# A change to a kernel

A Trainium2 kernel in raw Bass. Each change is traced through the code before it is run; then its result is given, and at the end why.

## The inputs

From the reference program:

~~~python
kernel_name = 'mk_recurrent_d2_jaxref_r4_1934f0'
~~~

The reference program's inputs, by name, type and shape:

~~~text
L0_attn_x: float32 [8, 512, 256]
L0_attn_w_qkv: float32 [768, 256]
L0_attn_w_out: float32 [256, 256]
L0_ffn_w_gate: int32 [768, 256]
L0_ffn_w_up: int32 [768, 256]
L0_ffn_w_down: int32 [256, 768]
L1_attn_in_proj_w: float32 [256, 768]
L1_attn_in_proj_b: float32 [768]
L1_attn_short_w: float32 [256, 1, 3]
L1_attn_short_b: float32 [256]
L1_attn_fw1: float32 [1, 64]
L1_attn_fb1: float32 [64]
L1_attn_fw2: float32 [64, 128]
L1_attn_fb2: float32 [128]
L1_attn_fw3: float32 [128, 512]
L1_attn_fb3: float32 [512]
L1_attn_out_w: float32 [256, 256]
L1_attn_out_b: float32 [256]
L1_ffn_wg1: float32 [256, 64]
L1_ffn_bg1: float32 [64]
L1_ffn_wg2: float32 [64, 40]
L1_ffn_bg2: float32 [40]
L1_ffn_We: float32 [20, 256, 256]
L1_ffn_be: float32 [20, 256]
~~~

## The kernel

This version passes the check below. Parts that the changes do not touch are left out, as marked.

~~~python
import math
import numpy as np
import concourse.bass as bass
from concourse import mybir
from contextlib import ExitStack
F32 = mybir.dt.float32
F32R = mybir.dt.float32r
F16 = mybir.dt.float16
I32 = mybir.dt.int32
U32 = mybir.dt.uint32
ALU = mybir.AluOpType
ACT = mybir.ActivationFunctionType
AX = mybir.AxisListType
P = 128
B, T, C = 8, 512, 256
NT = T // P
CC = C // P
NH, HD = 16, 16
NG, GH = 4, 4
SCALE = 1.0 / math.sqrt(HD)
# ... lines 21 to 31 left out
FQ = 512
NQ = FQ // P
# ... lines 34 to 40 left out
def at_least(eng, sem, value):
    if isinstance(value, int) and value <= 0:
        return
    eng.wait_ge(sem, value)
def program(nc, x, wqkvT, woutT, wguT, wdT, wg1, bg1, wg2, bg2, winT, bin_, short, wo2, bo2, fw1, fb1, fw2, fb2,
# ... lines 46 to 51 stand in the diff
    ctx = ExitStack()
    with ctx:
        sem = lambda name: ctx.enter_context(nc.semaphore(name))
        cursor = [-(-nc.sbuf_base // 32) * 32]
        def size(shape, dt):
            n = 2 if dt == F16 else 4
            for s in shape[1:]:
                n *= s
            return -(-n // 32) * 32
        def keep(name, shape, dt=F32):
            off = cursor[0]
            cursor[0] += size(shape, dt)
            return nc.alloc_sbuf_tensor_at(name, shape, dt, offset=off)
# ... lines 65 to 70 left out
        def at(name, shape, offset, dt=F32):
            return nc.alloc_sbuf_tensor_at(name, shape, dt, offset=offset)
        ident = keep("ident", [P, P])
# ... lines 74 to 91 left out
        before = keep("before", [P, P], F16)
# ... lines 93 to 101 left out
        Wgu_at = cursor[0]
# ... lines 103 to 105 left out
        xnT_at = cursor[0]
# ... lines 107 to 110 left out
        V_at = cursor[0]
# ... lines 112 to 152 left out
        assert 4 * T * (4 + 2 * FIRST_HALF) <= 4 * GH * 1280
# ... lines 154 to 157 left out
        assert cursor[0] <= nc.sbuf_usable_end
        cursor[0] = Wqkv_at
# ... lines 160 to 165 stand in the diff
        cursor[0] = xin_at + size([P, T], F32)
        ones = keep("ones", [P, P])
        per = keep("per", [P, 12, NE])
        peri = keep("peri", [P, 2, NE], I32)
        assert cursor[0] <= xn_at
        cursor[0] = xn_at
        spread = keep("spread", [P, 2, NBLK])
# ... lines 173 to 197 stand in the diff
        cursor[0] = s2_at + size(s2.shape, F32)
        bes = at("bes", [P, NE * C], s2_at + size([P, NT, C], F32))
        look2 = at("look2", [P, B * NT * TOPK, NE], s2_at + size([P, NT, C], F32) + size([P, NE * C], F32))
# ... lines 201 to 207 stand in the diff
        assert xn2T_at + 32 + size(xbT.shape, F32) <= early_at
        assert cursor[0] <= xn2T_at + 32
        cursor[0] = early_at
        pos = keep("pos", [P, B, NT, TOPK], U32)
# ... lines 212 to 218 stand in the diff
        cursor[0] = onehot_at
        shift = keep("shift", [P, NE])
# ... lines 221 to 223 left out
        assert cursor[0] <= rank_at
        block_expert = at("block_expert", [P, NBLK], rank_at, I32)
        Wes = at("Wes", [P, NE, CC, C], wes_at)
        assert wes_at + size(Wes.shape, F32) <= nc.sbuf_usable_end
        ramp_col = ident[:, 0:1]
        w_e = sem("w_e"); b_in = sem("b_in")
        PS = ctx.enter_context(nc.psum_tensor("PS", [P, 8, T], F32))
        def f(ap):
            return ap.bitcast(F32)
        def load_experts(sp, lo, hi):
# ... lines 234 to 243 stand in the diff
            for q_ in (2 * part, 2 * part + 1):
                for kc in range(2):
                    last = pe.matmul(PS[:, bank + 2 * half + part, C * (q_ % 2):C * (q_ % 2) + C],
                                     Fwd[:, kc, P * q_:P * q_ + P], src[:, 2 * half + kc, :],
                                     start=kc == 0, stop=kc == 1)
            last.then_inc(done, 1)
        ND = 20
        def x2_of(b, m):
            return s2[:, NT * b + 2 * m:NT * b + 2 * m + 2, :].rearrange("p t c -> p (t c)")
        def products(pe, out, lhs, rhs, chunks, stop=True):
            for c in range(chunks):
# ... lines 255 to 280 stand in the diff
            pe.wait_ge(U["dstep"], ND * b + 6)
            at_least(pe, U["o_sb"], 2 * b)
            for m in range(CC):
                products(pe, PS[:, 6 + m, :], lambda c: Z[:, 0, c, P * m:P * m + P], lambda c: Inv[:, c, :], NQ,
                         stop=False)
        def back_mixed(pe, b):
            pe.wait_ge(U["dstep"], ND * (b + 1))
            for m in range(CC):
                for c in range(NQ):
                    last = pe.matmul(PS[:, 6 + m, T // 2:T], Z[:, 1, c, P * m:P * m + P], Inv[:, c, 0:T // 2],
                                     start=False, stop=c == NQ - 1, skip_group_check=True)
# ... lines 292 to 357 stand in the diff
            t = [tmp[:, n, :] for n in range(4)]
            q = [tmq[:, n, :] for n in range(4)]
            if part == 0:
                dve.wait_ge(U["vf_sb"], 4 * b + 2)
                at_least(dve, U["dstep"], ND * b)
                mul(t[0], re(0), tb(HA, 0))
                mul(t[1], im(0), tb(HB, 0))
                mul(t[2], re(0), tb(HB, 0))
# ... lines 366 to 376 left out
            if part == 3:
                mul(q[3], im(0), tb(HN, 1))
                dve.wait_ge(U["vf_sb"], 4 * b + 4)
# ... lines 380 to 387 left out
            if part == 5:
# ... lines 389 to 391 left out
                step(dve.tensor_tensor(t[2], t[2], t[3], ALU.add))
            if part == 6:
                done(17)
                step(dve.tensor_tensor(flat(Z[:, 1, 0:2, :]), q[0], t[0], ALU.add))
                done(18)
                step(dve.tensor_tensor(flat(Z[:, 1, 2:4, :]), q[2], t[2], ALU.add))
        FILTER_PARTS = 7
# ... lines 399 to 409 stand in the diff
            for n in range(2):
                dve.wait_ge(U["s_ps"], 2 * b + n + 1)
# ... lines 412 to 432 stand in the diff
            @block.sync
            def _(sp):
# ... lines 435 to 437 left out
                sp.dma_start(ident[:, :], ident_c).then_inc(w_in, 16)
# ... lines 439 to 442 left out
                sp.dma_start(bg2b[:, :], bg2.partition_broadcast(P)).then_inc(w_in, 16)
                sp.dma_start(ramp[:, :], ramp_c.partition_broadcast(P)).then_inc(w_in, 16)
# ... lines 445 to 447 left out
            def _(pool):
# ... lines 449 to 453 left out
                pool.affine_select(out=before[:, :], in_=ones16[:, :], compare_op=ALU.is_gt, fill=0.0, base=0,
                                   pattern=[[1, P]], channel_multiplier=-1)
                pool.affine_select(out=mask16[:, :], in_=mask16[:, :], compare_op=ALU.is_ge, fill=MASK, base=0,
                                   pattern=[[-1, P]], channel_multiplier=1).then_inc(w_ms, 1)
# ... lines 458 to 461 left out
            def _(act):
# ... lines 463 to 465 left out
                act.activation(ident16[:, :], ident[:, :], ACT.Copy).then_inc(w_done, 1)
# ... lines 467 to 480 left out
        S = {n: sem("s_" + n) for n in names.split()}
# ... lines 482 to 501 left out
        S["mhi"] = sem("s_mhi")
        S["stack_in"] = [sem(f"s_stack_in{g}") for g in range(NG)]
        S["spilt"] = [sem(f"s_spilt{m}") for m in range(2)]
# ... lines 505 to 508 left out
        def route_step(dve, b, n, ins, wait=True):
            ins.then_inc(S["step"], 1)
            if wait:
                dve.wait_ge(S["step"], ROUTE_STEPS * b + n)
        def ranks(dve, b, bank, part):
            if part == 0:
                dve.wait_ge(S["counted"], b + 1)
                within = PS[:, bank, 0:NE * NT].rearrange("p (t e) -> p t e", t=NT)
                route_step(dve, b, 12, dve.tensor_tensor(
                    rank[:, :, :], within, next_row[:, :].unsqueeze(1).to_broadcast([P, NT, NE]), ALU.add))
                for k in range(TOPK):
                    route_step(dve, b, 13 + k, dve.tensor_tensor(
                        onehot[:, k, :, :], onehot[:, k, :, :], rank[:, :, :], ALU.mult), wait=k > 0)
                dve.tensor_tensor(next_row[:, :], next_row[:, :], PS[:, bank, NE * NT:NE * NT + NE], ALU.add
                                  ).then_inc(S["counts_in"], 1)
            if part == 1:
                for k in range(TOPK):
                    route_step(dve, b, 15 + k, dve.tensor_reduce(
                        out=posf[:, :, k], in_=onehot[:, k, :, :], op=ALU.add, axis=AX.X), wait=k > 0)
                dve.wait_ge(S["counts_in"], b + 1)
                dve.tensor_copy(rows_now[:, :, :], posf[:, :, :])
                dve.tensor_copy(row_in[:, bass.ds(b, 1), :, :].rearrange("p o t k -> p (o t) k"), posf[:, :, :]
                                ).then_inc(S["ranked"], 1)
                dve.wait_ge(S["ranked"], b + 1)
# ... lines 533 to 537 left out
        with nc.Block() as block:
            @block.sync
            def _(sp):
# ... lines 541 to 543 left out
                def spill(b):
                    for g in range(NG):
                        at_least(sp, S["stack_in"][g], STACKED * b)
                    for m, (src, n) in enumerate(((qhl, 0), (khl, 1), (qhl, 0), (khl, 1))):
                        sp.wait_ge(S["qk_lo"], 4 * b + m + 1)
                        sp.dma_start(qk_parts[n, m // 2], f(src[:, m // 2, :, :])).then_inc(S["spilt"][m // 2], 16)
# ... lines 550 to 568 left out
                def store_T(b):
                    sp.wait_ge(S["xn2T_sb"], b + 1)
                    sp.dma_start(xn2T_parts[b], xn2T[:, :, :]).then_inc(S["xn2T_out"], 16)
                def load_res(b):
                    sp.dma_start(xres[:, :, :], x[b].rearrange("(t p) d -> p t d", p=P)).then_inc(S["xres_in"], 16)
# ... lines 574 to 579 stand in the diff
                def load_filter():
                    sp.wait_ge(S["qk_ps"], 4 * B)
                    sp.wait_ge(S["v_ps"], 2 * B)
                    for dst, src in ((fw1s[:, :], fw1), (posr[:, :], pos_c), (fb1c[:, :], fb1), (fw2s[:, :], fw2),
# ... lines 584 to 598 stand in the diff
                def sequence(b, first=False, last=False, ahead=True):
# ... lines 600 to 614 left out
                    for g in range(NG + 1):
                        if g < NG:
                            rows_of_maxima(b, g)
                        if g > 0 and not last:
# ... lines 619 to 624 stand in the diff
                    stack(0, g)
# ... lines 626 to 640 left out
                sp.dma_start(bes[:, :], be.partition_broadcast(P)).then_inc(b_in, 16)
                sp.wait_ge(S["xn2T_out"], 16 * B)
                sp.wait_ge(S["spare_clear"], 16)
                sp.wait_ge(U["wo_in"], 16)
                sp.wait_ge(U["inv_in"], 16)
            @block.tensor
            def _(pe):
# ... lines 648 to 711 left out
                def down(b, first):
                    for t in range(NT):
# ... lines 714 to 720 left out
                        for i in range(NF):
# ... lines 722 to 727 left out
                            for part in (HI, LO):
                                ins = pe.matmul(PS[:, t // 2, C * (t % 2):C * (t % 2) + C],
# ... lines 730 to 753 left out
                def counts(b, bank):
                    pe.wait_ge(S["cnt"], b + 1)
                    of = lambda t, n: cnt[:, t:t + n, :].rearrange("p t e -> p (t e)")
                    pe.matmul(PS[:, bank, 0:NE * NT], before[:, :], of(0, NT), start=True, stop=False, skip_group_check=True)
                    for t in range(1, NT + 1):
                        last = pe.matmul(PS[:, bank, NE * t:NE * NT + NE], ones16[:, :], of(0, NT + 1 - t),
                                         start=False, stop=t == NT, skip_group_check=True)
                    last.then_inc(S["counted"], 1)
# ... lines 762 to 937 left out
                sequence(0, first=True)
# ... lines 939 to 955 stand in the diff
                    last = pe.matmul(PS[:, 4, 128 * n:128 * n + NBLK], ones[:, :], spread[:, n, :], start=True, stop=True)
                last.then_inc(r_ps, 1)
            @block.scalar
            def _(act):
# ... lines 960 to 963 left out
                def split_qk(b):
                    for m in range(4):
# ... lines 966 to 969 left out
                        dst = khl if m % 2 else qhl
                        act.activation(dst[:, m // 2, HI, :], PS[:, m % 2, :], ACT.Copy).then_inc(S["qk_hi"], 1)
# ... lines 972 to 994 left out
                def gate_of_output(b, first, last):
                    if not first and not last:
                        split_x(b + 1)
                    for n in range(2):
# ... lines 999 to 1003 left out
                        act.activation(G[:, 2 * n:2 * n + 2, :].rearrange("p t e -> p (t e)"), PS[:, n, :],
                                       ACT.Silu, scale=QSCALE).then_inc(S["g_sb"], 1)
# ... lines 1006 to 1011 left out
                def route_hidden(b):
                    act.wait_ge(S["hg_ps"], b + 1)
                    act.activation(hgT[:, :], PS[:, 7, :], ACT.Gelu, bias=bg1c[:, 0:1]).then_inc(S["hg_sb"], 1)
# ... lines 1015 to 1017 left out
                def exps(b, g, j):
# ... lines 1019 to 1024 left out
                    for n, width in enumerate(WIDTH):
                        act.wait_ge(S["st_ps"], 48 * b + 3 * hd + n + 1)
                        act.activation(PT[:, g % 2, j, 512 * n:512 * n + width], PS[:, 4 + n, 0:width], ACT.Exp,
                                       scale=SCALE).then_inc(S["exped"], 1)
                def keep_heads(b, g):
                    act.wait_ge(S["pv"], NG * b + g + 1)
                    if g == 0:
                        for half in S["spilt"]:
                            act.wait_ge(half, 32 * up_to(b + 2))
# ... lines 1034 to 1048 left out
                def filter_hidden():
                    act.wait_ge(f_ps, 1)
                    act.activation(h1s[:, :], PS[0:64, 0, :], ACT.Gelu, bias=fb1c[:, 0:1]).then_inc(f_sb, 1)
                    act.wait_ge(f_ps, 2)
                    act.activation(h2s[:, :], PS[:, 1, :], ACT.Gelu, bias=fb2c[:, 0:1]).then_inc(f_sb, 1)
                def filter_spectrum():
                    for half in range(2):
                        act.wait_ge(f_ps, 4 + 2 * half)
# ... lines 1057 to 1060 left out
                        act.wait_ge(f_ps, 5 + 2 * half)
# ... lines 1062 to 1068 left out
                def sequence(b, first=False, last=False):
# ... lines 1070 to 1081 left out
                    if not last:
                        hidden(b + 1, 0)
# ... lines 1084 to 1090 stand in the diff
                        hidden(b + 1, 2)
                split_x(0)
# ... lines 1093 to 1096 left out
                keep_v(0)
                sequence(0, first=True)
# ... lines 1099 to 1114 stand in the diff
                NORM_X1 = (xres, stats2, mv2, veps2, rstd2, xn2, "ln2_var", "ln2_std", "ln2_done")
                def norm_stats(b, norm):
                    src, st, _, _, _, _, var_sem, _, _ = norm
# ... lines 1118 to 1121 left out
                    for t in range(NT):
                        last = dve.bn_stats(st[:, t, :], src[:, t, :])
                    last.then_inc(S[var_sem], 1)
                def norm_variance(b, norm):
# ... lines 1126 to 1132 left out
                    dve.tensor_scalar(ve[:, :], m_[:, :, 1], EPS, None, ALU.add).then_inc(S[var_sem], 1)
                def norm_rows(b, norm):
                    src, _, m_, _, rs, dst, _, std_sem, done_sem = norm
# ... lines 1136 to 1138 left out
                    for t in range(NT):
                        dve.tensor_scalar(dst[:, t, :], src[:, t, :], m_[:, t, 0:1], rs[:, t:t + 1],
                                          ALU.subtract, ALU.mult).then_inc(S[done_sem], 1)
# ... lines 1142 to 1149 left out
                def split_qk(b, tiles):
                    for m in tiles:
                        dve.wait_ge(S["qk_hi"], 4 * b + m + 1)
                        dst = khl if m % 2 else qhl
                        dve.tensor_tensor(dst[:, m // 2, LO, :], PS[:, m % 2, :], f(dst[:, m // 2, HI, :]),
                                          ALU.subtract).then_inc(S["qk_lo"], 1)
                def gated(b, i):
                    dve.wait_ge(S["gu_ps"], 2 * NF * b + 2 * i + 2)
                    dve.wait_ge(S["silu_sb"], NF * b + i + 1)
                    if i >= 2:
                        dve.wait_ge(S["h_hi"], NF * b + i - 1)
                        dve.wait_ge(S["h_lo"], (NF - 1) * b + i - 1)
                    dve.scalar_tensor_tensor(out=h32[:, i % 2, :], in0=PS[:, BANK[i] + 1, :], scalar=QSCALE,
                                             in1=sil[:, i % 2, :], op0=ALU.mult, op1=ALU.mult
                                             ).then_inc(S["h32_sb"], 1)
# ... lines 1165 to 1177 left out
                def route_choice(b, part):
# ... lines 1179 to 1197 left out
                    if part == 3:
                        for k in range(TOPK):
                            route_step(dve, b, 10 + k, dve.tensor_tensor(
                                onehot[:, k, :, :], ramp[:, 0:NE].unsqueeze(1).to_broadcast([P, NT, NE]),
                                chf[:, :, k].unsqueeze(2).to_broadcast([P, NT, NE]), ALU.is_equal), wait=k > 0)
# ... lines 1203 to 1319 left out
                def block_tables():
                    made = [0]
                    def step(ins):
                        made[0] += 1
                        ins.then_inc(r_dve, 1)
# ... lines 1325 to 1369 left out
                for i in range(EARLY):
                    gated(0, i)
                sequence(0, first=True)
                with dve.Fori(1, B - 2) as b:
                    sequence(b)
# ... lines 1375 to 1386 stand in the diff
                def power(b, ve, rs, var_sem, std_sem):
                    pool.wait_ge(S[var_sem], 3 * b + 3)
# ... lines 1389 to 1393 left out
                def masks(b, ahead):
                    for g in range(NG):
                        if g == NG - 1 and ahead:
                            power(b + 2, veps, rstd, "ln_var", "ln_std")
                        for j in range(GH):
                            pool.wait_ge(S["exped"], 48 * b + 3 * (GH * g + j + 1))
                            pool.tensor_tensor(idle_p[:, GH * g + j:GH * g + j + 1], neghalf[:, 0:1],
                                               neghalf[:, 0:1], ALU.mult)
                            p = PT[:, g % 2, j, :]
                            first = p[:, 0:1024].rearrange("p (a k) -> p a k", a=2)[:, :, 0:P]
                            second = p[:, 896:896 + 2 * P].rearrange("p (a k) -> p a k", a=2)
                            for blocks in (first, second):
# ... lines 1406 to 1411 stand in the diff
                    if not first:
# ... lines 1413 to 1422 stand in the diff
                        pool.wait_ge(S["spare_clear"], 16)
                        pool.wait_ge(S["ranked"], b)
                        pool.wait_ge(S["ln2_done"], NT * b)
                        pool.tensor_tensor(idle_v[:, 1:2], neghalf[:, 0:1], neghalf[:, 0:1], ALU.mult)
# ... lines 1427 to 1452 left out
        xb_in = [sem(f"xb_in{h_}") for h_ in range(AHEAD // HALF)]
        yb_out = [sem(f"yb_out{h_}") for h_ in range(2)]
        transposed = sem("e_tr_of")
        NI = NBLK // RING
        POS_PARTS = 8
        def pos_in_blocks(dve, part):
            def step(n, ins):
                ins.then_inc(U["look"], 1)
                dve.wait_ge(U["look"], n)
            flat = lambda ap: ap.rearrange("p b t k -> p (b t k)")
# ... lines 1463 to 1476 left out
            else:
                rows = flat(row_in[:, :, :, :])
# ... lines 1479 to 1486 left out
        def load_block(sp, block, after=0):
# ... lines 1488 to 1491 left out
        W = {n: sem("e_" + n + "_of") for n in "xT out kept".split()}
# ... lines 1493 to 1496 left out
        with nc.Block() as block:
            @block.sync
            def _(sp):
                sp.wait_ge(S["sent"], 128 * B)
                for n in range(NBLK):
                    load_block(sp, n, after=n - AHEAD + 1)
                    if n == AHEAD:
                        sp.dma_start(bo2b[:, :], bo2.partition_broadcast(P)).then_inc(U["wo_in"], 16)
                sp.wait_ge(U["wo_in"], 32)
                for h_ in range(2):
                    sp.wait_ge(yb_out[h_], 16 * NI)
            @block.tensor
            def _(pe):
                def transposes(i, u):
                    n = RING * i + u
                    if n % HALF == 0:
                        pe.wait_ge(xb_in[n % AHEAD // HALF], 16 * HALF * (n // AHEAD + 1))
                    at_least(pe, W["xT"], RING * i + u - HALF + 1)
                    for c in range(CC):
                        last = pe.transpose(PS[:, u % HALF, P * c:P * c + P], xb[:, n % AHEAD, P * c:P * c + P],
                                            ident[:, :])
                    last.then_inc(transposed, 1)
                def expert_of(block):
                    return pe.value_load(block_expert[0:1, bass.ds(block, 1)], min_val=0, max_val=NE - 1)
                def turn(i, last=False):
                    nonlocal expert
                    for u in range(RING):
# ... lines 1524 to 1527 left out
                        for c in range(CC):
                            ins = pe.matmul(PS[:, HALF + u % HALF, 0:C], xbT[:, u, c, :],
# ... lines 1530 to 1542 left out
            def _(act):
                def turn(i, last=False):
                    for u in range(RING):
                        act.wait_ge(transposed, RING * i + u + 1)
                        at_least(act, W["out"], RING * (i - 1) + u + 1)
                        act.activation(xbT[:, u, :, :].rearrange("p c k -> p (c k)"), PS[:, u % HALF, 0:C],
                                       ACT.Copy).then_inc(W["xT"], 1)
                        if u % HALF == HALF - 1 and RING * i + u >= RING - 1:
                            store(RING * i + u - HALF)
                def store(n):
                    h_ = n // HALF
                    act.wait_ge(W["kept"], n + 1)
                    act.dma_start(half_rows(slots_out, h_), yb[:, HALF * (h_ % 2):HALF * (h_ % 2) + HALF, :]
                                  ).then_inc(yb_out[h_ % 2], 16)
# ... lines 1557 to 1559 left out
            def _(dve):
                def turn(i, last=False):
                    for u in range(RING):
# ... lines 1563 to 1566 left out
                        dve.tensor_tensor(yb[:, u, :], PS[:, HALF + u % HALF, 0:C], bes[:, bass.ds(expert * C, C)],
                                          ALU.add).then_inc(W["kept"], 1)
# ... lines 1569 to 1581 left out
        X = {n: sem("x_" + n) for n in "idle prem acc_sb sg_sb prod out_sb".split()}
        for n in ("x1_in", "got", "stored"):
            X[n] = [sem(f"x_{n}{e}") for e in range(2)]
# ... lines 1585 to 1607 left out
        def result_rows(dve, n):
            dve.wait_ge(X["sg_sb"], n + 1)
            dve.wait_ge(U["s_sb"], 2 * (n + 1))
            dve.tensor_tensor(acc[:, n % 2, :, :], sg[:, n % 2, :, :], s2[:, NT * n:NT * n + NT, :], ALU.mult
                              ).then_inc(X["prod"], 1)
            dve.wait_ge(X["prod"], n + 1)
            dve.wait_ge(X["x1_in"][n % 2], 16 * (n // 2 + 1))
            dve.tensor_tensor(sg[:, n % 2, :, :], acc[:, n % 2, :, :], x1b[:, n % 2, :, :], ALU.add
                              ).then_inc(X["out_sb"], 1)
        with nc.Block() as block:
# ... lines 1618 to 1633 left out
            @block.scalar
# ... lines 1635 to 1673 stand in the diff
                    pool.tensor_tensor(idle_q[:, 3:4], ramp_col[:, :], ramp_col[:, :], ALU.mult
# ... lines 1675 to 1680 left out
def constants():
    half = T // 2
# ... lines 1683 to 1695 left out
def kernel(**inputs):
# ... lines 1697 to 1705 left out
    short = np.concatenate([a["L1_attn_short_w"][:, 0, :], a["L1_attn_short_b"][:, None]], axis=1)
# ... lines 1707 to 1727 left out
~~~

## The check

Each version is built for the chip and then run in the instruction-level simulator with its race detector on. The run must end, and the outputs must be finite and agree with the reference within bounds. A version can fail by a data race, a semaphore race, a deadlock, NaN or inf, wrong values, a read of memory that it has not written, or a refusal by the build. The simulator fills memory that was never written with NaN and refuses most reads of bytes that still belong to an earlier tile.

## Change 1, to the kernel above

~~~diff
--- before.py
+++ after.py
@@ -46,6 +46,7 @@
             fw3, fb3, We, be, ident_c, ramp_c, pos_c, dft_c, idft_c, out):
     x1_rows = nc.dram_tensor("x1_rows", (B, T, C), F32, kind="Internal").ap()
     xn2T_parts = nc.dram_tensor("xn2T_parts", (B, P, CC, T), F32, kind="Internal").ap()
+    conv_rows = nc.dram_tensor("conv_rows", (1, 5 * C), F32, kind="Internal").ap()
     qk_parts = nc.dram_tensor("qk_parts", (2, 2, P, 2, T), F32, kind="Internal").ap()
     slots_in = nc.dram_tensor("slots_in", (NROWS, C), F32, kind="Internal").ap()
     slots_out = nc.dram_tensor("slots_out", (NBLK * P, C), F32, kind="Internal").ap()
@@ -160,6 +161,7 @@
         fw1s = keep("fw1s", [1, 64]); posr = keep("posr", [1, T]); fb1c = keep("fb1c", [64, 1])
         fw2s = keep("fw2s", [64, P]); fb2c = keep("fb2c", [P, 1]); fw3s = keep("fw3s", [P, C])
         fb3b = keep("fb3b", [P, C]); h1s = keep("h1s", [64, T])
+        inside = keep("inside", [4, T]); taps = keep("taps", [4, C]); bias_rows = keep("bias_rows", [4, C])
         assert cursor[0] <= xin_at
         HN = at("HN", [P, 2, 2, C], Wqkv_at)
         h2s = at("h2s", [P, T], xin_at)
@@ -173,25 +175,27 @@
         col = keep("col", [P, 4])
         Fwd = at("Fwd", [P, 2, FQ], Wgu_at)
         HA = at("HA", [P, 2, 2, C], Wgu_at + size(Fwd.shape, F32))
+        Win = at("Win", [P, CC, 2 * C], Wgu_at + size(Fwd.shape, F32) + size(HA.shape, F32))
         HB = at("HB", [P, 2, 2, C], Wd_at)
         Wo2 = at("Wo2", [P, CC, C], Wd_at + size(HB.shape, F32))
         v2 = at("v2", [P, NT, C], xnT_at)
+        tap_of = at("tap_of", [P, 3, C], xnT_at + size(v2.shape, F32))
         cursor[0] = xnT_at
         look = keep("look", [P, B * NT * TOPK, NE])
         row_last = keep("row_last", [P, B, NT, TOPK])
         row_more = keep("row_more", [P, B, NT, TOPK])
         assert cursor[0] <= qs_at
         cursor[0] = qs_at
-        xT = keep("xT", [P, CC, T])
-        Win = keep("Win", [P, CC, 2 * C])
+        xT = keep("xT", [P, CC, T + 2])
+        Wv = keep("Wv", [P, 3, CC, C])
         Inv = keep("Inv", [P, NQ, FQ])
-        Vf = keep("Vf", [P, 2, NQ, C])
+        Vf0 = keep("Vf0", [P, 2, NQ, C])
         Z = keep("Z", [P, 2, NQ, C])
         tmp = keep("tmp", [P, 4, 2 * C])
         tmq = keep("tmq", [P, 4, 2 * C])
         blocks_at = cursor[0]
-        vt = keep("vt", [P, CC, T + 2])
-        cv = keep("cv", [P, 2, CC, T])
+        Vf1 = keep("Vf1", [P, 2, NQ, C])
+        Vf = (Vf0, Vf1)
         assert cursor[0] <= V_at
         s2_at = V_at
         s2 = at("s2", [P, B * NT, C], s2_at)
@@ -201,7 +205,7 @@
         o32 = at("o32", [P, CC, T], xn2T_at + 32)
         AHEAD, RING, HALF = 12, 6, 3
         xb = at("xb", [P, AHEAD, C], blocks_at)
-        assert size(xb.shape, F32) <= size(vt.shape, F32) + size(cv.shape, F32)
+        assert blocks_at + size(xb.shape, F32) <= V_at
         xbT = at("xbT", [P, RING, CC, P], xn2T_at + 32)
         yb = at("yb", [P, RING, C], xin_at)
         assert xin_at + size(yb.shape, F32) <= Wgu_at
@@ -212,7 +216,6 @@
         idle_q = keep("idle_q", [P, 4])
         assert cursor[0] <= early_at + size(mrow.shape, F32)
         cursor[0] = early_at + size(mrow.shape, F32)
-        shortc = keep("shortc", [P, CC, 4])
         binc = keep("binc", [P, 4])
         assert cursor[0] <= early_at + size(mrow.shape, F32) + size(stats.shape, F32)
         bo2b = at("bo2b", [P, C], masks_at)
@@ -234,10 +237,10 @@
             for c in range(CC):
                 sp.dma_start(Wes[:, lo:hi, c, :], We[lo:hi, P * c:P * c + P, :].rearrange("e p n -> p e n")
                              ).then_inc(w_e, 16)
-        U = {n: sem("u_" + n) for n in """xT_in win_in inv_in wo_in edges vx_ps vx_sb conv0 conv tr v2_sb vf_ps vf_sb
+        U = {n: sem("u_" + n) for n in """xT_in win_in inv_in wo_in edges vr_ps vx_ps vx_sb v2_sb vf_ps vf_sb
             dstep look y_ps o_sb s_ps s_sb""".split()}
         m_in = sem("m_in"); r_pool = sem("r_pool"); r_dve = sem("r_dve"); r_ps = sem("r_ps")
-        t_in = sem("t_in"); f_ps = sem("f_ps"); f_sb = sem("f_sb")
+        t_in = sem("t_in"); rows_out = sem("rows_out"); taps_in = sem("taps_in"); w_taps = sem("w_taps"); in_set = sem("in_set"); bias_in = sem("bias_in"); f_ps = sem("f_ps"); f_sb = sem("f_sb")
         h_sb = sem("h_sb"); f_cf = sem("f_cf"); h_fix = sem("h_fix")
         PLAN_STEPS = 25
         def transform_part(pe, src, bank, half, part, done):
@@ -255,26 +258,36 @@
                 last = pe.matmul(out, lhs(c), rhs(c), start=c == 0, stop=stop and c == chunks - 1,
                                  skip_group_check=not stop)
             return last
-        X_BANK = (4, 5, 0, 1)
-        def project(pe, b, tiles=range(4)):
-            pe.wait_ge(U["xT_in"], 16 * (b + 1))
-            at_least(pe, U["vf_sb"], 4 * b)
-            for m in tiles:
-                products(pe, PS[:, X_BANK[m] if b == 0 else m, :], lambda c: Win[:, c, P * m:P * m + P],
-                         lambda c: xT[:, c, :], CC).then_inc(U["vx_ps"], 1)
-        def transposes(pe, b):
-            pe.wait_ge(U["conv"], 4 * (b + 1))
-            if b > 0:
-                at_least(pe, U["s_sb"], 2 * (b - 1))
-            for t in range(NT):
-                for m in range(CC):
-                    o = C * (t % 2) + P * m
-                    last = pe.transpose(PS[:, 4 + t // 2, o:o + P], cv[:, 0, m, P * t:P * t + P], ident[:, :])
-            last.then_inc(U["tr"], 1)
-        def forward(pe, b):
-            pe.wait_ge(U["vx_sb"], 4 * (b + 1))
-            for half in range(2):
+        def rows(pe, b, tiles):
+            for t in tiles:
+                if t == 0:
+                    pe.wait_ge(U["xT_in"], 16 * (b + 1))
+                    if b == 0:
+                        pe.wait_ge(U["edges"], 1)
+                        pe.wait_ge(w_taps, 3)
+                        pe.wait_ge(in_set, 4)
+                if t % 2 == 0:
+                    at_least(pe, U["v2_sb"], 2 * (b - 1) + t // 2 + 1)
+                out = PS[:, 4 + t // 2, C * (t % 2):C * (t % 2) + C]
+                for k in range(3):
+                    for c in range(CC):
+                        pe.matmul(out, xT[:, c, P * t + k:P * t + k + P], Wv[:, k, c, :],
+                                  start=k == 0 and c == 0, stop=False)
+                last = pe.matmul(out, inside[:, P * t:P * t + P], bias_rows[:, :], start=False, stop=True)
+                if t % 2:
+                    last.then_inc(U["vr_ps"], 1)
+        def project(pe, b):
+            at_least(pe, U["vf_sb"], 4 * (b - 1) + 2)
+            for m in range(2):
+                products(pe, PS[:, m, :], lambda c: Win[:, c, C + P * m:C + P * m + P],
+                         lambda c: xT[:, c, 1:T + 1], CC).then_inc(U["vx_ps"], 1)
+        def forward(pe, b, halves=range(2)):
+            for half in halves:
                 pe.wait_ge(U["v2_sb"], 2 * b + half + 1)
+                if half == 0:
+                    pe.wait_ge(U["vx_sb"], 2 * (b + 1))
+                else:
+                    at_least(pe, U["s_sb"], 2 * (b - 1))
                 for part in range(2):
                     transform_part(pe, v2, 0, half, part, U["vf_ps"])
         def back_whole(pe, b):
@@ -292,66 +305,39 @@
                 last.then_inc(U["y_ps"], 1)
         def project_out(pe, b, last):
             pe.wait_ge(U["o_sb"], 2 * (b + 1))
-            pe.wait_ge(U["v2_sb"], 2 * (B if last else b + 2))
-            if last:
-                pe.wait_ge(U["s_sb"], 2 * b)
+            pe.wait_ge(U["vf_sb"], 4 * (B if last else b + 2))
             for t in range(NT):
                 for c in range(CC):
-                    ins = pe.matmul(PS[:, 4 + t // 2, C * (t % 2):C * (t % 2) + C],
+                    ins = pe.matmul(PS[:, 2 + t // 2, C * (t % 2):C * (t % 2) + C],
                                     o32[:, c, P * t:P * t + P], Wo2[:, c, :], start=c == 0, stop=c == CC - 1)
                 if t % 2:
                     ins.then_inc(U["s_ps"], 1)
-        def projected(act, b, tiles):
-            for m in tiles:
-                act.wait_ge(U["vx_ps"], 4 * b + m + 1)
-                if m < 2:
-                    at_least(act, U["conv"], 4 * b)
-                dst = vt[:, m, 1:T + 1] if m < 2 else x2_of(b, m - 2)
-                act.activation(dst, PS[:, X_BANK[m] if b == 0 else m, :], ACT.Identity, bias=binc[:, m:m + 1]).then_inc(U["vx_sb"], 1)
-        def first_tap(act, b):
-            for m in range(CC):
-                act.wait_ge(U["vx_sb"], 4 * b + m + 1)
-                if m == 0:
-                    at_least(act, U["tr"], b)
-                    act.wait_ge(U["edges"], 2 if b > 0 else 1)
-                act.activation(cv[:, 0, m, :], vt[:, m, 0:T], ACT.Identity, scale=shortc[:, m, 0:1],
-                               bias=shortc[:, m, 3:4]).then_inc(U["conv0"], 1)
-        def keep_v_rows(act, b):
-            act.wait_ge(U["tr"], b + 1)
-            at_least(act, U["vf_ps"], 4 * b)
-            for half in range(2):
+        def projected(act, b):
+            for m in range(2):
+                act.wait_ge(U["vx_ps"], 2 * b + m + 1)
+                act.activation(x2_of(b, m), PS[:, m, :], ACT.Identity, bias=binc[:, 2 + m:3 + m]
+                               ).then_inc(U["vx_sb"], 1)
+        def keep_v_rows(act, b, halves):
+            for half in halves:
+                act.wait_ge(U["vr_ps"], 2 * b + half + 1)
+                at_least(act, U["vf_ps"], 4 * (b - 1) + 2 * (half + 1))
                 act.activation(v2[:, 2 * half:2 * half + 2, :].rearrange("p t c -> p (t c)"), PS[:, 4 + half, :],
                                ACT.Copy).then_inc(U["v2_sb"], 1)
-        def transformed(act, b):
-            for n in range(4):
+        def transformed(act, b, halves=range(2)):
+            for n in [2 * half + part for half in halves for part in range(2)]:
                 act.wait_ge(U["vf_ps"], 4 * b + n + 1)
                 if n == 0:
-                    at_least(act, U["dstep"], ND * b)
-                act.activation(Vf[:, n // 2, 2 * (n % 2):2 * (n % 2) + 2, :].rearrange("p q c -> p (q c)"),
+                    at_least(act, U["dstep"], ND * (b - 1))
+                act.activation(Vf[b % 2][:, n // 2, 2 * (n % 2):2 * (n % 2) + 2, :].rearrange("p q c -> p (q c)"),
                                PS[:, n, :], ACT.Copy).then_inc(U["vf_sb"], 1)
-        def short_filter(dve, b):
-            for k in (1, 2):
-                for m in range(CC):
-                    if k == 1:
-                        dve.wait_ge(U["conv0"], 2 * b + m + 1)
-                        at_least(dve, U["tr"], b)
-                    else:
-                        dve.wait_ge(U["conv"], 4 * b + m + 1)
-                    if k == 2:
-                        dve.wait_ge(U["vx_sb"], 4 * b + 2)
-                        dve.wait_ge(U["edges"], 2 if b > 0 else 1)
-                    dve.scalar_tensor_tensor(out=cv[:, 2 - k, m, :], in0=vt[:, m, k:k + T],
-                                             scalar=shortc[:, m, k:k + 1],
-                                             in1=cv[:, k - 1, m, :], op0=ALU.mult, op1=ALU.add
-                                             ).then_inc(U["conv"], 1)
         def with_filter(dve, b, part):
             def step(ins):
                 ins.then_inc(U["dstep"], 1)
             def done(n):
                 dve.wait_ge(U["dstep"], ND * b + n)
             flat = lambda ap: ap.rearrange("p q c -> p (q c)")
-            re = lambda h_: flat(Vf[:, h_, 0:2, :])
-            im = lambda h_: flat(Vf[:, h_, 2:4, :])
+            re = lambda h_: flat(Vf[b % 2][:, h_, 0:2, :])
+            im = lambda h_: flat(Vf[b % 2][:, h_, 2:4, :])
             tb = lambda t_, h_: flat(t_[:, h_, :, :])
             def mul(at, a_, b_):
                 step(dve.tensor_tensor(at, a_, b_, ALU.mult))
@@ -399,11 +385,13 @@
         def filtered(dve, b):
             for part in range(FILTER_PARTS):
                 with_filter(dve, b, part)
+                if part == 3:
+                    branch_out(dve, b - 1)
         def gated(dve, b):
             for m in range(CC):
                 dve.wait_ge(U["y_ps"], 2 * b + m + 1)
                 if m == 0:
-                    dve.wait_ge(U["vx_sb"], 4 * (b + 1))
+                    dve.wait_ge(U["vx_sb"], 2 * (b + 1))
                     at_least(dve, U["s_ps"], 2 * b)
                 dve.tensor_tensor(o32[:, m, :], PS[:, 6 + m, :], x2_of(b, m), ALU.mult).then_inc(U["o_sb"], 1)
         def branch_out(dve, b):
@@ -412,21 +400,24 @@
                 if n == 0:
                     dve.wait_ge(U["o_sb"], 2 * (b + 1))
                 dve.tensor_tensor(s2[:, bass.ds(NT * b + 2 * n, 2), :],
-                                  PS[:, 4 + n, :].rearrange("p (t c) -> p t c", t=2),
+                                  PS[:, 2 + n, :].rearrange("p (t c) -> p t c", t=2),
                                   bo2b[:, :].unsqueeze(1).to_broadcast([P, 2, C]), ALU.add
                                   ).then_inc(U["s_sb"], 1)
         def next_rows_T(act, b):
-            act.dma_start(xT[:, :, :], xn2T_parts[b]).then_inc(U["xT_in"], 16)
+            act.dma_start(xT[:, :, 1:T + 1], xn2T_parts[b]).then_inc(U["xT_in"], 16)
         def pe_turn(pe, b):
             last = b == B - 1
+            if b == 0:
+                rows(pe, 1, (0, 1))
             if not last:
+                rows(pe, b + 1, (2, 3))
                 project(pe, b + 1)
             back_whole(pe, b)
             if not last:
-                transposes(pe, b + 1)
+                forward(pe, b + 1)
             back_mixed(pe, b)
-            if not last:
-                forward(pe, b + 1)
+            if b + 2 < B:
+                rows(pe, b + 2, (0, 1))
             project_out(pe, b, last)
         w_in = sem("w_in"); w_ms = sem("w_ms"); w_zero = sem("w_zero"); w_hi = sem("w_hi"); w_done = sem("w_done")
         with nc.Block() as block:
@@ -574,6 +565,11 @@
                 def rows_of_maxima(b, g):
                     sp.wait_ge(S["mrow_sb"], NG * b + g + 1)
                     sp.dma_start(f(qs[M0:M0 + 2, GH * g:GH * g + GH, :]), mrow[:, :]).then_inc(S["m_in"], 16)
+                def turn_taps():
+                    for n, src in enumerate((short[:, :, 0], short[:, :, 1], short[:, :, 3], short[:, :, 2], bin_[:, 0:CC])):
+                        sp.dma_start(conv_rows[0:1, C * n:C * n + C].rearrange("o (c p) -> p (o c)", p=P), src,
+                                     allow_slow_non_contiguous=True
+                                     ).then_inc(rows_out, 16)
                 def clear_spare():
                     sp.dma_start(slots_in.rearrange("(e r) d -> r e d", r=CAP)[0:P, :, :],
                                  nothing[:, :].unsqueeze(1).to_broadcast([P, NE, C])).then_inc(S["spare_clear"], 16)
@@ -584,15 +580,23 @@
                                      (fb2c[:, :], fb2), (fw3s[:, :], fw3),
                                      (fb3b[:, :], fb3.partition_broadcast(P))):
                         sp.dma_start(dst, src).then_inc(m_in, 16)
+                    sp.wait_ge(rows_out, 16 * 5)
+                    sp.dma_start(taps[:, :], conv_rows[0, 0:4 * C].rearrange("(k c) -> k c", c=C)).then_inc(taps_in, 16)
+                    for n, src in enumerate((conv_rows[0:1, 4 * C:5 * C], conv_rows[0:1, 4 * C:5 * C], dft_c[0:1, 0:C],
+                                             conv_rows[0:1, 4 * C:5 * C])):
+                        sp.dma_start(bias_rows[n:n + 1, :], src).then_inc(taps_in, 16)
                 def load_transform():
                     sp.wait_ge(S["gu_ps"], 2 * NF * B)
                     sp.dma_start(Fwd[:, :, :], dft_c.rearrange("(c p) n -> p c n", p=P)).then_inc(t_in, 16)
+                    sp.dma_start(Win[:, :, :], winT.rearrange("(c p) n -> p c n", p=P)).then_inc(U["win_in"], 16)
+                    sp.dma_start(tap_of[:, 0:2, :].rearrange("p k c -> p (k c)"),
+                                 conv_rows[0:1, 0:2 * C].partition_broadcast(P)).then_inc(U["win_in"], 16)
+                    sp.dma_start(tap_of[:, 2, :], conv_rows[0:1, 3 * C:4 * C].partition_broadcast(P)
+                                 ).then_inc(U["win_in"], 16)
                 def load_convolution():
                     sp.wait_ge(S["st_ps"], 48 * B)
-                    sp.dma_start(Win[:, :, :], winT.rearrange("(c p) n -> p c n", p=P)).then_inc(U["win_in"], 16)
-                    sp.dma_start(xT[:, :, :], xn2T_parts[0]).then_inc(U["xT_in"], 16)
-                    sp.dma_start(binc[:, :], bin_).then_inc(U["win_in"], 16)
-                    sp.dma_start(shortc[:, :, :], short).then_inc(U["win_in"], 16)
+                    sp.dma_start(xT[:, :, 1:T + 1], xn2T_parts[0]).then_inc(U["xT_in"], 16)
+                    sp.dma_start(binc[:, :], bin_).then_inc(bias_in, 16)
                     sp.dma_start(Inv[:, :, :], idft_c.rearrange("(c p) n -> p c n", p=P)).then_inc(U["inv_in"], 16)
                     sp.wait_ge(S["down_ps"], 2 * B)
                     sp.dma_start(Wo2[:, :, :], wo2.rearrange("(c p) n -> p c n", p=P)).then_inc(U["wo_in"], 16)
@@ -619,6 +623,7 @@
                             stack(b + 1, g - 1)
                     if first:
                         clear_spare()
+                        turn_taps()
                 load_x(0)
                 spill(0)
                 for g in range(NG):
@@ -939,17 +944,15 @@
                 with pe.Fori(1, B - 1) as b:
                     sequence(b)
                 sequence(B - 1, last=True)
-                pe.wait_ge(U["win_in"], 16 * 3)
-                project(pe, 0, (0, 1))
+                rows(pe, 0, range(NT))
+                project(pe, 0)
                 route_transposes(B - 1)
-                project(pe, 0, (2,))
+                forward(pe, 0, (0,))
                 route_hidden(B - 1, B)
+                forward(pe, 0, (1,))
                 route_logits(B - 1)
-                project(pe, 0, (3,))
-                transposes(pe, 0)
-                counts(B - 1, 3)
+                counts(B - 1, 6)
                 pe.wait_ge(S["counts_in"], B)
-                forward(pe, 0)
                 pe.wait_ge(r_pool, 1)
                 pe.wait_ge(r_dve, PLAN_STEPS)
                 for n in range(2):
@@ -1084,7 +1087,7 @@
                         hidden(b + 1, 1)
                         keep_v(b + 1)
                     if last:
-                        act.wait_ge(U["win_in"], 16 * 3)
+                        act.wait_ge(bias_in, 16)
                     split_output(b)
                     if not last:
                         silu_of_gate(b + 1, 2)
@@ -1099,16 +1102,14 @@
                 with act.Fori(1, B - 1) as b:
                     sequence(b)
                 sequence(B - 1, last=True)
-                projected(act, 0, (0, 1))
-                first_tap(act, 0)
+                keep_v_rows(act, 0, range(2))
+                projected(act, 0)
                 keep_x1T(B - 1)
-                projected(act, 0, (2,))
                 route_hidden(B - 1)
+                transformed(act, 0, (0,))
                 route_exps(B - 1)
-                projected(act, 0, (3,))
+                transformed(act, 0, (1,))
                 next_rows_T(act, 1)
-                keep_v_rows(act, 0)
-                transformed(act, 0)
             @block.vector
             def _(dve):
                 NORM_X = (xin, stats, mv, veps, rstd, xn, "ln_var", "ln_std", "ln_done")
@@ -1375,12 +1376,11 @@
                 sequence(B - 2, ahead=False)
                 sequence(B - 1, last=True, ahead=False)
                 norm(B - 1, NORM_X1)
-                short_filter(dve, 0)
                 route_logits(B - 1)
                 for part in range(4):
                     route_choice(B - 1, part)
                 for part in range(2):
-                    ranks(dve, B - 1, 3, part)
+                    ranks(dve, B - 1, 6, part)
                 block_tables()
             @block.gpsimd
             def _(pool):
@@ -1406,6 +1406,22 @@
                                 last = pool.affine_select(out=blocks, in_=blocks, compare_op=ALU.is_ge, fill=0.0,
                                                           base=0, pattern=[[0, 2], [1, P]], channel_multiplier=-1)
                             last.then_inc(S["masked"], 1)
+                def conv_bias():
+                    pool.wait_ge(taps_in, 16 * 5)
+                    pool.memset(inside[:, :], 1.0).then_inc(in_set, 1)
+                    pool.wait_ge(in_set, 1)
+                    pool.affine_select(out=inside[:, :], in_=inside[:, :], compare_op=ALU.is_ge, fill=0.0, base=-1,
+                                       pattern=[[1, T]], channel_multiplier=1).then_inc(in_set, 1)
+                    pool.wait_ge(in_set, 2)
+                    pool.affine_select(out=inside[:, :], in_=inside[:, :], compare_op=ALU.is_ge, fill=0.0, base=T + 1,
+                                       pattern=[[-1, T]], channel_multiplier=-1).then_inc(in_set, 1)
+                    pool.tensor_tensor(bias_rows[:, :], bias_rows[:, :], taps[:, :], ALU.mult).then_inc(in_set, 1)
+                def conv_weights():
+                    pool.wait_ge(U["win_in"], 16 * 3)
+                    for k in range(3):
+                        pool.tensor_tensor(Wv[:, k, :, :], Win[:, :, 0:C],
+                                           tap_of[:, k, :].unsqueeze(1).to_broadcast([P, CC, C]), ALU.mult
+                                           ).then_inc(w_taps, 1)
                 def sequence(b, first=False, last=False, ahead=True):
                     hidden_low(b, 3)
                     hidden_low(b, 4)
@@ -1413,10 +1429,13 @@
                         power(b - 1, veps2, rstd2, "ln2_var", "ln2_std")
                     if first:
                         power(b + 1, veps, rstd, "ln_var", "ln_std")
+                    if last:
+                        conv_bias()
                     masks(b, ahead)
                     if last:
-                        pool.memset(vt[:, :, 0:1], 0.0)
-                        pool.memset(vt[:, :, T + 1:T + 2], 0.0).then_inc(U["edges"], 1)
+                        pool.memset(xT[:, :, 0:1], 0.0)
+                        pool.memset(xT[:, :, T + 1:T + 2], 0.0).then_inc(U["edges"], 1)
+                        conv_weights()
                         pool.wait_ge(S["ln_done"], NT * B)
                         pool.memset(ones[:, :], 1.0).then_inc(r_pool, 1)
                     if not first:
@@ -1635,39 +1654,30 @@
             def _(act):
                 for b in range(B):
                     last = b == B - 1
+                    if b == 0:
+                        keep_v_rows(act, 1, (0,))
                     if not last:
-                        projected(act, b + 1, (0, 1))
-                        first_tap(act, b + 1)
-                        projected(act, b + 1, (2, 3))
+                        keep_v_rows(act, b + 1, (1,))
+                        projected(act, b + 1)
                         if b + 2 < B:
                             next_rows_T(act, b + 2)
-                        keep_v_rows(act, b + 1)
+                        transformed(act, b + 1)
                     first_choice(act, b)
-                    if not last:
-                        transformed(act, b + 1)
+                    if b + 2 < B:
+                        keep_v_rows(act, b + 2, (0,))
                     silu_of_mixture(act, b)
             @block.vector
             def _(dve):
                 for b in range(B):
-                    last = b == B - 1
                     if b > 0:
                         filtered(dve, b)
-                        branch_out(dve, b - 1)
-                    if not last:
-                        short_filter(dve, b + 1)
-                    if b > 0:
                         result_rows(dve, b - 1)
-                    if not last:
-                        gated(dve, b)
+                    gated(dve, b)
                     second_choice(dve, b)
-                    if last:
-                        gated(dve, b)
-                        branch_out(dve, b)
-                        result_rows(dve, b)
+                branch_out(dve, B - 1)
+                result_rows(dve, B - 1)
             @block.gpsimd
             def _(pool):
-                pool.memset(vt[:, :, 0:1], 0.0)
-                pool.memset(vt[:, :, T + 1:T + 2], 0.0).then_inc(U["edges"], 1)
                 for n in range(B):
                     at_least(pool, X["acc_sb"], n - 1)
                     at_least(pool, X["idle"], n)
~~~

### Trace

1. Hunks in order.
   - New DRAM `conv_rows`.
   - New `inside`, `taps`, `bias_rows` after `h1s`.
   - `Win` moves behind `HA`. `tap_of` goes behind `v2`. `xT` grows to T+2, `Wv` is new, `Vf` becomes a pair, `vt`/`cv`/`shortc` go.
   - The `xb` space assert is changed.
   - Semaphores `vr_ps`, `rows_out`, `taps_in`, `w_taps`, `in_set`, `bias_in` are added.
   - The short convolution becomes shifted matmuls, `rows` (banks 4, 5). `project` now makes two tiles in banks 0, 1. `project_out` moves to banks 2, 3.
   - `branch_out` moves into `filtered`, and `pe_turn` is reordered.
   - Sync gets `turn_taps` and new loads. The PE tail of block one is reordered, and counts move from bank 3 to 6. Act, DVE and Pool queues follow.

2. Mathematics of `rows`. Data sits at columns 1..512 of `xT`, columns 0 and 513 are zero. Slice `P*t+k` for k=0,1,2 gives x[t+k-1], as the old `vt[:, m, k:k+T]` did. Weights are `Win[:, :, 0:C]` times `tap_of[:, k]`. `conv_rows` holds tap0, tap1, bias, tap2, bin; `tap_of` takes 0:2C and 3C:4C, so the taps are 0, 1, 2. This agrees.

3. Bias term. The first select keeps p+j-1 >= 0, which zeros only row 0, j=0. The second keeps 513-p-j >= 0, which zeros only row 3, j=511. Rows 0 and 3 are tap0 and tap2, rows 1 and 2 tap1 and the bias. Row 2 of `bias_rows` is `dft_c[0, 0:C]`, the time-zero cosine row; its scale is in left-out lines. The structure is right.

4. Counts. `taps_in`: 1+4 DMAs, wait 80. `rows_out`: 5 DMAs, wait 80. `win_in`: Win plus two tap loads, wait 48. `in_set`: memset, two selects, product = 4, and PE waits 4. `w_taps`: 3. The product follows wait 80, which covers both of its inputs. All agree.

5. Space from `qs_at`: xT 2*514*4=4112, rounded to 4128; Wv 6144; five buffers of 8192 = 40960. So `blocks_at` is +51232, Vf1 ends at +59424, and xb (12288) at +63520. The old end was 61472. The distance to `V_at` is in left-out lines; the assert guards it. `inside` starts 6976 bytes past `Wqkv_at` and `bias_rows` ends at 11072, against a left-out size.

6. Could Pool overwrite live query data through the `xT` edges or `Wv`? Both follow `masks(B-1)`, whose last wait is `exped` 48B, and each exp waited for `st_ps`. All score matmuls are finished, so this closes.

7. Block three, b=0. `rows(1,(0,1))` waits xT_in 32, v2_sb 1. `rows(1,(2,3))` waits v2_sb 2. `project(1)` waits vf_sb 2, and transformed(0) brought it to 4. `forward(1)` waits v2_sb 3, vx_sb 4, then s_sb 0. Act's `next_rows_T(2)` overwrites xT after `vr_ps` 4 and `vx_ps` 4, so both readers are done.

8. Deadlock near `branch_out` in part 3? At b=1 DVE waits vf_sb 8, then s_ps 1. PE's `project_out(0)` waits o_sb 2 (from `gated(0)`, already issued) and vf_sb 8. Before it, `rows(2,(0,1))` waits xT_in 48, from Act after projected(1). `transformed(2)` waits dstep 20, which is filter 0 complete. No cycle appears.

9. Banks 2, 3 at the last trip: the wait on `s_sb` 2b is gone. PE waits o_sb 16, incremented by `gated(7)`, which waits for y_ps and stands after `filtered(7)` with `branch_out(6)`. DVE is a strict FIFO queue, so those reads completed earlier. A middle trip, b=3: `forward(4)` waits s_sb 6. Both close.

10. Buffers v2 and Vf. Act writes half 0 of v2 for batch 2 after vf_ps 6, the last half-0 transform of batch 1. Vf[0] is rewritten by batch 2 after dstep 20. Closed.

11. End of block one on PE. Old order: `project(pe, 0, (0, 1))` with `X_BANK = (4, 5, 0, 1)`, hence banks 4, 5; then `route_transposes(B - 1)`; only then tile 2 in bank 0, and later tile 3 in bank 1. New order: `rows(pe, 0, range(NT))` in banks 4, 5, then `project(pe, 0)` into `PS[:, m, :]`, banks 0, 1, before `route_transposes(B - 1)`.

12. What occupies banks 0, 1 then? `down` writes `PS[:, t // 2, ...]`, so t=0..3 covers banks 0 and 1 and raises `down_ps`. Its result goes to the residual feeding `norm(B - 1, NORM_X1)`, whose rows `route_transposes(B - 1)` presumably needs (lines left out). Passing that call would have proved the banks were read.

13. Which waits guard the new `project(0)`? `at_least(pe, U["vf_sb"], 4 * (b - 1) + 2)` is -2 at b=0, so nothing. In `rows(0)`, `v2_sb` thresholds are -1 and 0: nothing. `xT_in` 16 comes from sync after `st_ps` 48B. `in_set` comes from Pool after `taps_in`, `edges` after `exped` 48B, and `w_taps` after `win_in` too; the latter follows `gu_ps` 2*NF*B. Pool's wait on `ln_done` is after these and concerns the first norm. None follows a reader of down(B-1).

14. Could the PE's last sequence itself wait for that reader? Those lines are left out. In steady trips the next writer of banks 0, 1 would carry that wait, but the last trip has no next batch. The old choice of banks 4, 5 for the first two tiles fits banks 0, 1 still being busy.

15. The Trainium skill's PSUM page says a TensorE write and a ScalarE read of one bank and quadrant at the same time collide, and that safety needs a semaphore guard by bank. Instruction length of `rows(0)` is no such order.

16. Remaining: `counts(B-1, 6)` uses bank 6, with `ranks` moved alike. `forward(0)` half 0 waits vx_sb 2 before reusing banks 0, 1. The final tables write bank 4 after v2_sb 2. `tap_of` lands beside `v2` over the old xnT after `gu_ps`; other readers of xnT are in left-out lines.

17. Weighing: block three and the arithmetic hold. The one unguarded place is `project(pe, 0)` over banks 0, 1 while the scalar engine may still be reading the last `down` result. A conflict of that kind would be reported as a race before values are compared. The hidden end of the PE's last sequence leaves room for a pass.

Verdict before the run: it fails with a data race (chance of passing: 41 in 100).

### Result

The version passed the check.

## Why change 1 passed

A near version failed with a semaphore race:

~~~text
SemaphoreRace: Pool (I-5083) waits for semaphore $103 u_win_in >= 48, which can be met by SP (I-549) (incremented it to 16), SP (I-550) (incremented it to 32), SP (I-551) (incremented it to 48) and also by SP (I-550) (incremented it to 32), SP (I-551) (incremented it to 48), SP (I-563) (incremented it to 64): on hardware the wait may pass after either.
~~~

From that version to this one:

~~~diff
--- before.py
+++ after.py
@@ -241,5 +241,5 @@
             dstep look y_ps o_sb s_ps s_sb""".split()}
         m_in = sem("m_in"); r_pool = sem("r_pool"); r_dve = sem("r_dve"); r_ps = sem("r_ps")
-        t_in = sem("t_in"); rows_out = sem("rows_out"); taps_in = sem("taps_in"); w_taps = sem("w_taps"); in_set = sem("in_set"); f_ps = sem("f_ps"); f_sb = sem("f_sb")
+        t_in = sem("t_in"); rows_out = sem("rows_out"); taps_in = sem("taps_in"); w_taps = sem("w_taps"); in_set = sem("in_set"); bias_in = sem("bias_in"); f_ps = sem("f_ps"); f_sb = sem("f_sb")
         h_sb = sem("h_sb"); f_cf = sem("f_cf"); h_fix = sem("h_fix")
         PLAN_STEPS = 25
@@ -597,5 +597,5 @@
                     sp.wait_ge(S["st_ps"], 48 * B)
                     sp.dma_start(xT[:, :, 1:T + 1], xn2T_parts[0]).then_inc(U["xT_in"], 16)
-                    sp.dma_start(binc[:, :], bin_).then_inc(U["win_in"], 16)
+                    sp.dma_start(binc[:, :], bin_).then_inc(bias_in, 16)
                     sp.dma_start(Inv[:, :, :], idft_c.rearrange("(c p) n -> p c n", p=P)).then_inc(U["inv_in"], 16)
                     sp.wait_ge(S["down_ps"], 2 * B)
@@ -1088,5 +1088,5 @@
                         keep_v(b + 1)
                     if last:
-                        act.wait_ge(U["win_in"], 16 * 4)
+                        act.wait_ge(bias_in, 16)
                     split_output(b)
                     if not last:
~~~

The fragile place is the Pool wait in `conv_weights`, `pool.wait_ge(U["win_in"], 16 * 3)`. It releases the multiplications that read `Win` and `tap_of`. Exactly three DMAs may raise `u_win_in`: the `Win` load and the two `tap_of` loads in `load_transform`. Their full total is 48, so 48 proves that all three landed.

The near version also let `binc` raise `u_win_in`, and Act waited for `16 * 4`. The message says the Pool wait for 48 can be met by I-549, I-550 and I-551, or by I-550, I-551 and I-563. The second set omits I-549, likely the `Win` load, with I-563 likely the `binc` load. Sync issues `binc` after `st_ps` reaches 48 * 8 = 384, and no printed line waits there for the first three loads.

The version that passed sends `binc` to `bias_in`, and Act waits for 16 there. No fourth source can fill the count.

The deciding rule is the message's: a wait must not be reachable with the help of an increment that is ordered neither after the wait nor after the increments that the wait counts. The Trainium skill's DMA page gives the hardware ground: DMAs finish independently, and sharing a semaphore in flight can release a wait before the earlier data landed. `taps_in` at 80 and `rows_out` at 80 are likewise full totals. Harm from the near version on a chip is possible, not run.

The trace in hindsight. Step 17 went wrong in calling `project(pe, 0)` "the one unguarded place". Steps 13 and 14 had shown only that no printed wait names the reader of `down`. Step 12 had only presumed how that result reaches `route_transposes(B - 1)`. Absence from the printed waits was turned into a race, and step 13's "None follows a reader" was wider than its evidence. The race detector reported nothing on banks 0 and 1; the printed lines do not name the order that holds there.

Step 4 counted 48 correctly but omitted `bias_in` and never asked why `binc` needs its own semaphore. The pair `.then_inc(bias_in, 16)` and `act.wait_ge(bias_in, 16)`, beside `pool.wait_ge(U["win_in"], 16 * 3)`, showed before the run that the 48 has only three sources. The byte sums of step 5 and the thresholds of steps 7 to 10 recount correctly.

To carry over. When a change adds or moves DMA loads, list every DMA that can raise each semaphore before each wait, and check that the threshold is the full total of those possibly in flight, leaving out any that is ordered after the increments counted. A bank reuse whose guard is not printed is an open question, not a finding.
